# A change to a kernel

A Trainium2 kernel in raw Bass for eight cores. Each change is traced through the code before it is run; then its result is given, and at the end why.

## The inputs

The reference program's inputs, by name, type and shape, before any split over the cores:

~~~text
L0_attn_x: float32 [8, 2048, 1024]
L0_attn_W_in: float32 [1024, 3072]
L0_attn_b_in: float32 [3072]
L0_attn_k0: float32 [1, 1024, 128]
L0_attn_k1: float32 [1, 1024, 128]
L0_attn_gamma: float32 [1024]
L0_attn_beta: float32 [1024]
L0_attn_W_out: float32 [1024, 1024]
L0_attn_b_out: float32 [1024]
L0_ffn_enc_W: float32 [1024, 2048]
L0_ffn_enc_b: float32 [2048]
L0_ffn_s2c_W: float32 [2048, 64]
L0_ffn_s2c_b: float32 [64]
L0_ffn_rW1: float32 [64, 64]
L0_ffn_rb1: float32 [64]
L0_ffn_rW2: float32 [64, 8]
L0_ffn_rb2: float32 [8]
L0_ffn_We1: float32 [8, 64, 1024]
L0_ffn_be1: float32 [8, 1024]
L0_ffn_We2: float32 [8, 1024, 64]
L0_ffn_be2: float32 [8, 64]
L0_ffn_c2s_W: float32 [64, 2048]
L0_ffn_c2s_b: float32 [2048]
L0_ffn_dec_W: float32 [2048, 1024]
L0_ffn_dec_b: float32 [1024]
L0_ffn_ln_g: float32 [1024]
L0_ffn_ln_b: float32 [1024]
~~~

## The kernel

This version passes the check below. Parts that the changes do not touch are left out, as marked.

~~~python
import math
import numpy as np
import concourse.bass as bass
import concourse.mybir as mybir
from concourse.bass_utils import run_bass_kernel_spmd
F32 = mybir.dt.float32
BF16 = mybir.dt.bfloat16
Alu = mybir.AluOpType
Act = mybir.ActivationFunctionType
AX = mybir.AxisListType.X
D = 1024
CH = 128
TQ = 512
NTQ = TQ // CH
class Ticks:
# ... lines 16 to 27 left out
    def up(self, name, *key):
        return self._up(1, name, key)
    def dma(self, name, *key):
        return self._up(16, name, key)
    def at(self, name, *key):
        if self.known is None:
            return self.sem(name), 1
        return self.sem(name), self.known[name, key]
# ... lines 36 to 42 left out
def make_consts():
# ... lines 44 to 48 left out
    half = np.arange(128) % 64
# ... lines 50 to 76 left out
LATE = (2, 3, 0, 1)
# ... lines 78 to 80 left out
def in_turn(n):
    out = [(0, 1)]
    for g in range(n):
        out += [(g, 2), (g, 6), (g, 5), (g, 7)]
        if g + 1 < n:
            out.append((g + 1, 1))
        out += [(g, 4), (g, 3)]
# ... lines 88 to 98 stand in the diff
QUADS = {}
for _k in PROJ:
    for _g in range(2):
        QUADS[_k, _g, 0] = len(QUADS)
for _g in range(2):
    QUADS["out", _g, 0] = len(QUADS)
for _g in range(4):
    QUADS["enc", _g, 0] = len(QUADS)
for _g in range(2):
    for _j in range(2):
        QUADS["dec", _g, _j] = len(QUADS)
def chunk_order(NQ):
    out = []
# ... lines 112 to 118 stand in the diff
                    out += [(PROJ[i], 0, h, (j, s), 0) for i in range(3) for s in range(2) for j in range(2)]
                else:
                    out += [(PROJ[i], a, h, pr, 0) for i, pr in in_turn(3)]
# ... lines 122 to 128 stand in the diff
def _build(T, known):
    NQ = T // TQ
    nc = bass.Bass("TRN2", target_bir_lowering=False)
    ticks = Ticks(nc, known)
    up, dma, at, every = ticks.up, ticks.dma, ticks.at, ticks.all
# ... lines 134 to 140 left out
    tw = nc.dram_tensor("tw", [4 * len(QUADS), 128, K1], F32, kind="Internal").ap()
# ... lines 142 to 145 left out
    s_m = sb("s_m", 128, 11264)
    s_r2 = sb("s_r2", 128, 7168)
    s_u = sb("s_u", 128, 4096)
# ... lines 149 to 174 left out
    pb = [nc.alloc_psum_tensor("pb%d" % i, [128, 512], F32).ap() for i in range(8)]
    F_R, F_I, G_R, G_I, IDENT, JOIN = (s_cons[:, i * 128:(i + 1) * 128] for i in range(6))
    CHUNKS = chunk_order(NQ)
# ... lines 178 to 197 stand in the diff
    def xs(n):
        return s_cv[:, n * 1024:(n + 1) * 1024]
    s_lng, s_lnb, s_decb = xs(2), xs(3), xs(4)
# ... lines 201 to 206 left out
    def dst(kind, g, th, s):
        if kind == "x2":
            return blk(s_r2, 2 * th + g)[:, s * 512:(s + 1) * 512].rearrange("p (t c) -> p t c", c=256)
        if kind in ("v", "x1"):
# ... lines 211 to 216 stand in the diff
            return s_b2[:, 4 * g + 2 * s:4 * g + 2 * s + 2].unsqueeze(2).broadcast_to([128, 2, 256])
        if kind in ("v", "x1"):
# ... lines 219 to 224 left out
        if kind in PROJ:
# ... lines 226 to 238 left out
    def stat(name, t):
        o = (("ln12", "ln3", "ln4", "ln5", "ln6").index(name) * 4 + t) * 24
        return lambda lo, hi: s_st[:, o + lo:o + hi]
# ... lines 242 to 247 left out
    MHALF, ZERO = s_half[:, 0:2], s_half[:, 2:3]
# ... lines 249 to 252 left out
    def staging(m):
        return s_m[:, 4096 + m * 1024:][:, 0:1024] if m < 3 else blk(s_r2, 6)
    SUMMED = [("out", g, 0) for g in range(2)] + [("enc", g, 0) for g in range(4)]
    SUMMED += [("dec", g, j) for g in range(2) for j in range(2)]
    def blocks_in(eng, n):
        kind, g, sub = SUMMED[n]
        for m, (i, j) in enumerate(((0, 0), (0, 1), (1, 0), (1, 1))):
            eng.dma_start(as_chunk(home(n)[m]), quarter(kind, g, i, j, sub)).then_inc(*dma("tw_in", n, m))
    def sums_out(eng, n):
        b11, b12, b21, b22 = home(n)
        quad = QUADS[SUMMED[n]]
        eng.wait_ge(*at("qsum", n))
        for m, src in enumerate((b11, b22, b12, b21)):
            eng.dma_start(tw[4 * quad + m], src).then_inc(*dma("tw_out%d" % quad, m))
# ... lines 267 to 281 left out
    def sync_program(sp):
# ... lines 283 to 311 left out
        def rows(q, t):
            return dx[q * TQ + t * 128:q * TQ + (t + 1) * 128, :]
# ... lines 314 to 333 left out
        def gates_in(f, pair):
# ... lines 335 to 340 left out
            else:
                sp.wait_ge(*every("tw_out%d" % QUADS["enc", 3, 0]))
            for e in range(2):
                row = gdram[f % 2, 2 * pair + e:2 * pair + e + 1, :].broadcast_to([64, 512])
                sp.dma_start(s_g[64 * e:64 * e + 64, (pair % 2) * 512:(pair % 2 + 1) * 512], row
                             ).then_inc(*dma("gates%d" % (pair % 2), f, pair, e))
        sp.dma_start(IDENT, dcI[:, :]).then_inc(*dma("ident"))
        for t in range(NTQ):
            sp.dma_start(utile(t), rows(0, t)).then_inc(*dma("x%d" % t, 0))
# ... lines 350 to 369 stand in the diff
                    if f == 0 and i in (9, 17, 25):
                        sums_out(sp, 6 + (9, 17, 25).index(i))
                    load(("enc", f, g, pr, 0))
            for h in range(2):
                if a < NQ:
# ... lines 375 to 380 left out
                    else:
                        for i, (g, pr) in enumerate(in_turn(3)):
                            if a == 1 and h == 0 and i == 0:
                                sp.wait_ge(*every("tw_out%d" % QUADS[SUMMED[8]]))
# ... lines 385 to 412 left out
            if f >= 0:
                if a < NQ:
                    sp.wait_ge(*at("gate", a, 0, 3))
                    sp.wait_ge(*at("fwd", a, 0, 7))
                sp.wait_ge(*at("s2c", f))
                sp.dma_start(s_small[0:64, :], dw["L0_ffn_c2s_W"][:, 0:1024]
                             ).then_inc(*dma("c2sw", f, 0))
# ... lines 420 to 436 stand in the diff
                for i, (g, pr) in enumerate(side_by_side()):
                    if i == 0 and a < NQ:
                        sp.wait_ge(*at("inv", a, 1, 7))
                        if a + 1 < NQ:
# ... lines 441 to 450 stand in the diff
                        load(("dec", f, g, pr, sub))
                        if a < NQ and i == 9 and sub == 1:
                            sp.wait_ge(*at("c2s", f, 15))
                            sp.dma_start(s_small.rearrange("p (kc m) -> p kc m", m=64),
                                         dw["L0_ffn_s2c_W"].rearrange("(kc p) m -> p kc m", p=128)
                                         ).then_inc(*dma("s2cw", a))
# ... lines 457 to 464 stand in the diff
                             dw["L0_ffn_s2c_W"].rearrange("(kc p) m -> p kc m", p=128)).then_inc(*dma("s2cw", 0))
        for t in range(NTQ):
            sp.wait_ge(*every("x1out%d" % t))
            sp.wait_ge(*every("yout%d" % t))
    def tensor_program(pe):
        def product(kind, s, g, pr, bset, *waits):
# ... lines 471 to 473 left out
            for w in waits:
                pe.wait_ge(*w)
            if pr in READ_BEFORE:
                pe.wait_ge(*at("aev" if kind == "enc" and pr != 3 else "ev", kind, s, g, READ_BEFORE[pr]))
            for sub in range(nk // 4):
# ... lines 479 to 481 left out
                for c in range(2):
                    for kc in range(4):
                        ka = sub * 4 + kc
                        first = pr in OPENS and c == 0 and ka == 0
                        last = c == 1 and ka == nk - 1
# ... lines 487 to 500 left out
        def plain(i, h, s, j, th):
# ... lines 502 to 508 left out
            for c in range(2):
                for kc in range(4):
                    first, last = j == 0 and c == 0 and kc == 0, j == 1 and c == 1 and kc == 3
# ... lines 512 to 519 left out
            mm.then_inc(*up("mm", kind, 0, h, (j, s), th))
        def turn_xn(a, t, half):
            src = utile(t) if a == 0 else xs(t % 2)
            bank = pb[6 + half] if a == 0 else pb[7]
            if half == 0:
                pe.wait_ge(*at("app", "xn", a, t))
            if a == 0 and t:
                pe.wait_ge(*at("xn_dv" if half else "xn_at", a, t - 1, 4 * half + 3))
            elif a and half:
                pe.wait_ge(*at("xn_at", a, t, 3))
            elif a and t:
                pe.wait_ge(*at("xn_at", a, t - 1, 7))
            for k in range(4):
# ... lines 533 to 548 stand in the diff
            pe.wait_ge(*at("sig", f, g, th, s))
            for c in range(2):
                n = g * 4 + 2 * s + c
                mm = pe.matmul(pb[6][64 * c:64 * c + 64, th * 256:(th + 1) * 256],
# ... lines 553 to 557 left out
            else:
                mm.then_inc(*up("s2c_part", f, g, th, s))
# ... lines 560 to 661 left out
        def spectra(cj, half):
            pe.wait_ge(*at("taps_ev", 1, 1))
            if cj or half:
                pe.wait_ge(*at("kev", cj - (half == 0), 1 - half, 1))
            rhs = s_cv[:, 2048 + cj * 1024 + half * 512:][:, 0:512]
            pe.matmul(pb[4][:, :], F_R, rhs, start=True, stop=True)
            pe.matmul(pb[5][:, :], F_I, rhs, start=True, stop=True).then_inc(*up("kfwd", cj, half))
# ... lines 669 to 671 left out
            turn_xn(0, t, 1)
        for p in range(-1, NQ):
# ... lines 674 to 684 stand in the diff
                        else:
                            waits = (at("sig", f, g - 2, 1, 0), at("ev", *before, "C11"), at("ev", *before, "C12"))
                    elif g == 0:
                        waits = (at("xfS", f, {6: "S2", 5: "S1", 7: "S3", 3: "S4"}.get(pr, "S1")),)
                    product("enc", f, g, pr, g % 2, *waits)
# ... lines 690 to 695 stand in the diff
                            ready += 1
# ... lines 697 to 700 left out
            for h in range(2):
                if a == 0:
                    for n, (i, s, j, th) in enumerate(plain_slots()):
                        if n < 4 and h == 0:
                            pe.wait_ge(*at("xn_dv" if j else "xn_at", 0, 2 * th + 1, 4 * j + 3))
                        if j == 0 and th == 0 and (h or n >= 8):
                            ib, sb_ = divmod((i * 2 + s - 2) % 6, 2)
                            pe.wait_ge(*at("ev", PROJ[ib], 0, h if n >= 8 else 0, ("C21", "C22")[sb_]))
# ... lines 709 to 731 left out
                elif a < NQ:
                    for n, (g, pr) in enumerate(in_turn(3)):
                        kind = PROJ[g]
                        waits = ()
                        if pr == 1 and g < 2 and h == 0:
                            e = 2 + g
                            waits = (at("sig", f, e, 1, 0), at("ev", "enc", f, e, "C11"), at("ev", "enc", f, e, "C12"))
                        elif pr == 1 and g < 2:
                            waits = (at("relu", f, 15), at("mul", a, 0, 7))
                        elif pr == 1:
                            waits = (at("ev", "v", a, h, "C21"), at("ev", "v", a, h, "C12"))
                        elif g == 0 and h == 0:
                            waits = (at("xnS", a, {6: "S2", 5: "S1", 7: "S3", 3: "S4"}.get(pr, "S1")),)
# ... lines 745 to 783 left out
                elif f >= 0:
                    if h == 0:
                        pe.wait_ge(*at("gates_ev", f))
                    for n in range(18):
                        if n < 16:
                            first_layer(f, 16 * h + n)
# ... lines 790 to 796 stand in the diff
                            waits = (at("relu", f, 31), at("mul", a, 1, 7))
                        else:
                            waits = (at("mul", 0, 1, 7), at("ev", "x2", 0, 1, "C22"))
# ... lines 800 to 810 stand in the diff
                            inverse(a, 1, 6 + n)
# ... lines 812 to 819 left out
            if f >= 0:
                for n, (g, pr) in enumerate(side_by_side()):
                    waits = ()
                    if pr == 1:
                        waits = (at("c2s", f, 15),)
                        if a < NQ:
                            waits += (at("ev", "out", a, g, "C21"), at("ev", "out", a, g, "C11"),
                                      at("ev", "out", a, g, "C12"))
                        else:
                            waits += (at("relu", f, 31),)
                    elif g == 0 and pr in (6, 5, 7, 3):
                        waits = (at("dS", f, {6: "S2", 5: "S1", 7: "S3", 3: "S4"}[pr]),)
                    product("dec", f, g, pr, g, *waits)
# ... lines 833 to 840 stand in the diff
            sub = 1 if kind == "dec" else 0
            X, Y, Z = (part(pb[3 * bset + i]) for i in range(3))
            pr, th, c = {"a": (1, 0, 0), "C11": (2, 0, 0), "b": (6, 0, 1), "c": (7, 1, 1), "C22": (7, 1, 1),
# ... lines 844 to 849 left out
            if step in ("a", "b", "c"):
                dv.tensor_tensor(kept, X, bias(kind, g, th, c), Alu.add).then_inc(*up("ev", kind, s, g, step))
            elif step == "C21":
                dv.tensor_tensor(to, X, bias(kind, g, th, c), Alu.add).then_inc(*up("ev", kind, s, g, step))
            elif step == "C11":
                dv.tensor_tensor(to, kept, Y, Alu.add).then_inc(*up("ev", kind, s, g, step))
# ... lines 856 to 869 left out
        def stats(name, s, t, src):
            st = stat(name, t)
# ... lines 872 to 879 left out
            dv.tensor_scalar(st(20, 21), st(12, 13), -1.0, None, Alu.mult).then_inc(*up("st_" + name, s, t))
# ... lines 881 to 903 left out
                dv.tensor_tensor(T4, ring[1, 0], T2, Alu.subtract).then_inc(*up("tw", kind, h))
# ... lines 905 to 930 left out
        def gate(a, h, u):
# ... lines 932 to 936 left out
                dv.tensor_tensor(x1, pb[7][:, :], x1, Alu.mult).then_inc(*up("gate", a, h, u))
# ... lines 938 to 961 left out
        def choose(f):
# ... lines 963 to 977 left out
            dv.tensor_tensor(lg3, pr3, per_e(REC), Alu.mult).then_inc(*up("chosen", f))
        def sums(buf, size, name, key, which, blocks):
            for m in which:
                to, left, right, op = blocks[m]
                dv.drain()
                dv.tensor_tensor(blk(buf, to, size), blk(buf, left, size), blk(buf, right, size), op
# ... lines 984 to 997 stand in the diff
            f = NQ - 1
            for t in (0, 1):
                u, st = utile(t), stat("ln5", t)
# ... lines 1001 to 1003 left out
                if q == 3:
# ... lines 1005 to 1008 left out
                    dv.tensor_scalar(st(20, 21), st(12, 13), -1.0, None, Alu.mult).then_inc(*up("st_ln5", f, t))
        def last_affine(t):
            f, st, u = NQ - 1, stat("ln5", t), utile(t)
            dv.wait_ge(*at("rs_ln5", f, t))
            dv.wait_ge(*at("lngb", f - 1, 1))
            dv.scalar_tensor_tensor(u, u, st(20, 21), s_lng, Alu.add, Alu.mult)
            dv.drain()
# ... lines 1016 to 1021 stand in the diff
        dv.wait_ge(*at("gb", 1))
        for t in range(NTQ):
            to = blk(s_m, 2 * (t // 2) + 1)
            dv.wait_ge(*at("tp_xn", 0, t, 7))
            for kc in range(4, 8):
                dv.tensor_scalar(to[:, (kc - 4) * 256 + (t % 2) * 128:][:, 0:128],
                                 pb[7][:, (kc - 4) * 128:(kc - 3) * 128], s_gA[:, kc:kc + 1], s_bA[:, kc:kc + 1],
                                 Alu.mult, Alu.add).then_inc(*up("xn_dv", 0, t, kc))
# ... lines 1030 to 1036 stand in the diff
                    for what, t in after_slot(n):
                        if f >= 1 and what == "st5":
                            dv.wait_ge(*at("sigd", f - 1, t))
                            stats("ln5", f - 1, t, utile(t))
                        if f >= 1 and what == "st6":
                            dv.wait_ge(*at("aff", f - 1, t))
                            stats("ln6", f - 1, t, utile(t))
# ... lines 1044 to 1054 left out
            for h in range(2):
# ... lines 1056 to 1112 left out
                if f >= 0 and a < NQ:
                    for u in range(8):
                        mul(a, h, u)
                        if u >= 2:
                            gate(a, h, u - 2)
                        if u == 4:
                            weigh(f, 2 * h)
                    weigh(f, 2 * h + 1)
                elif f >= 0:
# ... lines 1122 to 1154 stand in the diff
                    if n == 2:
                        for t in (0, 1):
                            if a < NQ:
                                dv.wait_ge(*at("x1out%d" % t, a))
                                dv.wait_ge(*at("app", "ln4", a, t))
                            else:
                                dv.wait_ge(*at("yout%d" % t, f - 1))
                    if n == 8:
                        for t in (2, 3):
                            if a < NQ:
                                dv.wait_ge(*at("x1out%d" % t, a))
                                dv.wait_ge(*at("app", "ln4", a, t))
                            else:
                                dv.wait_ge(*at("yout%d" % t, f - 1))
# ... lines 1169 to 1178 stand in the diff
                                    dv.wait_ge(*every("tw_out%d" % QUADS[PROJ[i], h, 0]))
                    if 6 <= n <= 9 and a < NQ:
                        sums(s_r2, 1024, "xfS", a, (("S1", "S2", "S3", "S4")[n - 6],), SEVEN)
                    if a == NQ and n == 11:
                        for t in (2, 3):
                            dv.wait_ge(*at("sigd", f, t))
                            stats("ln5", f, t, utile(t))
                        last_part_stats(0)
                    if a == NQ and n == 12:
# ... lines 1188 to 1197 stand in the diff
                sums(s_r2, 1024, "xfS", 0, ("S1", "S2", "S3", "S4"), SEVEN)
# ... lines 1199 to 1204 stand in the diff
            ac.wait_ge(*at("rs_" + name, s, t))
            return ac.activation(to, src, Act.Identity, bias=st(18 + n, 19 + n), scale=st(16 + n, 17 + n))
        def xn_turned(a, t, half):
            for k in range(4):
                kc = 4 * half + k
                bank = pb[6 + half] if a == 0 else pb[7]
                to = blk(s_m, 2 * (t // 2) + half)[:, k * 256 + (t % 2) * 128:][:, 0:128]
# ... lines 1212 to 1219 stand in the diff
                ac.wait_ge(*at("tp_xf", a, t, 4 * half + 3))
                ac.copy(to, pb[6 + half].rearrange("p (c t) -> p c t", t=128)).then_inc(*up("xf_at", a, t, half))
        def kept_enc(f, g, step):
            n = {"a": 0, "b": 1, "c": 2}[step]
            ac.wait_ge(*at("mm", "enc", f, g, {"a": 1, "b": 6, "c": 7}[step], 0))
            ac.copy(tmp(g % 2, n), pb[3 * (g % 2)][:, :]).then_inc(*up("aev", "enc", f, g, step))
        def spikes(f, g, th, s):
            n = SPIKES.index((g, th, s))
            buf = blk(s_hb, n % 6, 512)
            if th == 1 and s == 0:
                ac.wait_ge(*at("mm", "enc", f, g, 4, 0))
                src = pb[3 * (g % 2)]
            else:
                ac.wait_ge(*at("ev", "enc", f, g, {(0, 0): "C11", (1, 1): "C22", (0, 1): "C12"}[th, s]))
# ... lines 1234 to 1257 left out
        def rows(q, t):
            return dy[q * TQ + t * 128:q * TQ + (t + 1) * 128, :]
        def store_x1(a, t):
            ac.wait_ge(*at("res1", a, t))
            ac.dma_start(rows(a, t), utile(t)).then_inc(*dma("x1out%d" % t, a))
        def z_of(a, t):
            ac.wait_ge(*at("z%d" % t, a))
            normed("ln12", a, t, utile(t), utile(t)).then_inc(*up("app", "z", a, t))
        def sigmoid_dec(f, t):
            ac.wait_ge(*at("ev", "dec", f, 1, "C21" if t >= 2 else "C12"))
            ac.activation(utile(t), utile(t), Act.Sigmoid, bias=ZERO).then_inc(*up("sigd", f, t))
# ... lines 1269 to 1273 left out
        def content(f):
            ac.wait_ge(*at("s2c", f))
# ... lines 1276 to 1281 stand in the diff
        def load(dst_, src, sem):
            ac.dma_start(dst_, src).then_inc(*dma(sem, dst_.tensor.name, dst_.offset))
        ac.wait_ge(*at("memset"))
        for t in range(NTQ):
            normed("ln12", 0, t, utile(t), utile(t), 1).then_inc(*up("app", "xn", 0, t))
# ... lines 1287 to 1290 left out
        for cj, k in enumerate(("L0_attn_k0", "L0_attn_k1")):
            load(s_cv[:, cj * 1024:(cj + 1) * 1024].rearrange("p (c t) -> p c t", t=128),
                 dw[k][0].rearrange("(c p) t -> p c t", p=128), "setup")
        load(s_cons[:, 256:512].rearrange("p (s b) -> p s b", b=128), dcG.rearrange("s p b -> p s b"), "setup")
        load(s_cons[:, 640:768], dcJ[:, :], "setup")
# ... lines 1296 to 1302 stand in the diff
                    if pr == 1:
                        kept_enc(f, g, "a")
# ... lines 1305 to 1315 left out
                    for what, t in after_slot(n):
                        if f >= 1 and what == "st5":
                            sigmoid_dec(f - 1, t)
                        if f >= 1 and what == "ap5":
                            normed("ln5", f - 1, t, utile(t), utile(t)).then_inc(*up("app", "ln5", f - 1, t))
                        if f >= 1 and what == "ap6":
                            normed("ln6", f - 1, t, utile(t), utile(t)).then_inc(*up("app", "ln6", f - 1, t))
                        if a < NQ and what == "ap12":
                            normed("ln12", a, t, xs(t % 2), xs(t % 2), 1).then_inc(*up("app", "xn", a, t))
# ... lines 1325 to 1342 stand in the diff
                    gates_out(f)
                if f >= 0:
# ... lines 1345 to 1370 stand in the diff
            u = utile(t)[:, lo:hi]
            ac.activation(u, u, Act.Sigmoid, bias=ZERO).then_inc(*up("sigq", f, t, q))
        for t in (2, 3):
            sigmoid_dec(f, t)
        for t in (0, 1):
# ... lines 1376 to 1387 stand in the diff
            if m == 0:
                gp.wait_ge(*at("tw_in", n, 3))
                gp.tensor_tensor(b11, b12, b11, Alu.subtract)
            if m == 1:
                gp.tensor_tensor(b12, b22, b12, Alu.subtract)
            if m == 2:
                gp.drain()
                gp.tensor_tensor(b22, b22, b11, Alu.subtract)
            if m == 3:
                gp.drain()
                gp.tensor_tensor(b21, b21, b22, Alu.subtract).then_inc(*up("qsum", n))
        def power(name, s, t):
            st = stat(name, t)
            k = 2 if name == "ln12" else 1
            gp.wait_ge(*at("st_" + name, s, t))
            gp.tensor_tensor(st(16, 16 + k), st(14, 14 + k), MHALF[:, 0:k], Alu.pow)
            gp.drain()
            gp.tensor_tensor(st(18, 18 + k), st(16, 16 + k), st(20, 21).broadcast_to([128, k]), Alu.mult
                             ).then_inc(*up("rs_" + name, s, t))
        def combine(a, h, u):
# ... lines 1408 to 1425 left out
            gp.tensor_tensor(m3, m2, zr, Alu.subtract).then_inc(*up("w", a, h, u))
            if i == 3 and a + 1 < NQ:
                z = blk(s_cv, u % 3, 2048).rearrange("p (m c) -> p m c", c=512)[:, 0:3:2, :]
                gp.dma_start(zcar[2 * h + cj], z).then_inc(*dma("spill%d%d" % (h, cj), a))
        def add_bout(a, t):
            gp.wait_ge(*at("app", "z", a, t))
            gp.wait_ge(*at("bo", a))
            gp.tensor_tensor(utile(t), utile(t), s_bias[:, :], Alu.add).then_inc(*up("bout", a, t))
        def affine(f, t):
            fl = f if f + 1 < NQ else f - 1
            gp.wait_ge(*at("app", "ln5", f, t))
            gp.wait_ge(*at("lngb", fl, 1))
# ... lines 1438 to 1445 stand in the diff
        def sum_dec(f, m):
            to, left, right, op = {"S1": (4, 2, 3, Alu.add), "S3": (2, 0, 2, Alu.subtract),
                                   "S2": (0, 4, 0, Alu.subtract), "S4": (1, 1, 0, Alu.subtract)}[m]
# ... lines 1449 to 1453 left out
        def load(dst_, src):
            gp.dma_start(dst_, src, allow_slow_non_contiguous=True).then_inc(*dma("setup2", dst_.tensor.name, dst_.offset))
# ... lines 1456 to 1458 left out
        for i, (to, name) in enumerate(((s_gA, "L0_attn_gamma"), (s_bA, "L0_attn_beta"))):
            gp.dma_start(to[:, :], dw[name].rearrange("(kc p) -> p kc", p=128), allow_slow_non_contiguous=True
                         ).then_inc(*dma("gb", i))
# ... lines 1462 to 1469 left out
        load(s_rb1[:, :], dw["L0_ffn_rb1"].unsqueeze(1))
        load(s_rb2[:, :], dw["L0_ffn_rb2"].unsqueeze(0).broadcast_to([128, 8]))
# ... lines 1472 to 1494 stand in the diff
                        if f >= 1 and what == "ap5":
                            affine(f - 1, t)
                        if f >= 1 and what == "st6":
                            power("ln6", f - 1, t)
# ... lines 1499 to 1505 left out
                if f == 0:
                    for m in range(4):
                        sum_part(9, m)
                for h in range(2):
                    for u in range(8):
# ... lines 1511 to 1528 stand in the diff
                gp.wait_ge(*at("mm", "dec", f, 1, 1, 1))
                sum_dec(f, "S2")
                gp.wait_ge(*at("mm", "dec", f, 1, 2, 1))
                sum_dec(f, "S4")
# ... lines 1533 to 1541 stand in the diff
        block.tensor(tensor_program)
        block.vector(vector_program)
# ... lines 1544 to 1564 left out
~~~

## The check

Each version is built for the chip and then run in the instruction-level simulator with its race detector on. The run must end, and the outputs must be finite and agree with the reference within bounds. A version can fail by a data race, a semaphore race, a deadlock, NaN or inf, wrong values, a read of memory that it has not written, or a refusal by the build. The simulator fills memory that was never written with NaN and refuses most reads of bytes that still belong to an earlier tile.

## Change 1, to the kernel above

~~~diff
--- before.py
+++ after.py
@@ -88,11 +88,16 @@
     return out
 def side_by_side():
     return [(g, p) for p in (1, 2, 6, 5, 7, 4, 3) for g in range(2)]
+def out_order():
+    return [(g, p) for p in (1, 5, 2, 6, 7, 4, 3) for g in range(2)]
+def enc_order():
+    out = [(0, 1), (0, 2), (1, 1), (1, 2), (0, 6), (0, 5), (0, 7), (1, 6), (0, 4), (0, 3), (1, 5), (1, 7)]
+    return out + [(2, 1), (1, 4), (1, 3)] + in_turn(4)[15:]
 def plain_slots():
     return [(i, s, j, th) for i in range(3) for s in range(2) for j in range(2) for th in range(2)]
 PROJ = ("v", "x1", "x2")
 SPIKES, SPIKE_SLOT = [], []
-for _n, (_g, _pr) in enumerate(in_turn(4)):
+for _n, (_g, _pr) in enumerate(enc_order()):
     if _pr in (2, 7, 4, 3):
         SPIKES.append((_g,) + {2: (0, 0), 7: (1, 1), 4: (1, 0), 3: (0, 1)}[_pr])
         SPIKE_SLOT.append(_n)
@@ -112,7 +117,7 @@
     for p in range(-1, NQ):
         f, a = p, p + 1
         if f >= 0:
-            out += [("enc", f, g, pr, 0) for g, pr in in_turn(4)]
+            out += [("enc", f, g, pr, 0) for g, pr in enc_order()]
         for h in range(2):
             if a < NQ:
                 if a == 0:
@@ -122,7 +127,7 @@
             if f >= 0:
                 out += [(w, f, 2 * h + i, 0, 0) for i in range(2) for w in ("we1", "we2")]
         if a < NQ:
-            out += [("out", a, g, pr, 0) for g, pr in side_by_side()]
+            out += [("out", a, g, pr, 0) for g, pr in out_order()]
         if f >= 0:
             out += [("dec", f, g, pr, j) for g, pr in side_by_side() for j in range(2)]
     return out
@@ -178,20 +183,21 @@
     SLOT = {key: n for n, key in enumerate(CHUNKS)}
     A_OF = {1: 0, 2: 1, 3: 6, 4: 3, 5: 4, 6: 5, 7: 2}
     A5_OF = {1: 0, 2: 1, 3: 1, 4: 3, 5: 4, 6: 0, 7: 2}
+    OUT_OF = {1: 2, 2: 3, 3: 3, 4: 1, 5: 4, 6: 2, 7: 0}
     def operand(kind, pr):
         if kind in PROJ:
             return s_m[:, A_OF[pr] * 1024:][:, 0:1024]
         if kind == "enc":
             return s_r2[:, A_OF[pr] * 1024:][:, 0:1024]
         if kind == "out":
-            return s_r2[:, A5_OF[pr] * 1024:][:, 0:1024]
+            return s_r2[:, OUT_OF[pr] * 1024:][:, 0:1024]
         return s_m[:, A5_OF[pr] * 2048:][:, 0:2048]
     def blk(buf, n, size=1024):
         return buf[:, n * size:(n + 1) * size]
     def v_of(h):
-        return s_m[:, 7168:9216] if h == 0 else s_u[:, 0:2048]
+        return s_m[:, 7168:9216] if h == 0 else s_u[:, 2048:4096]
     def x1_of(h):
-        return s_m[:, 9216:11264] if h == 0 else s_u[:, 2048:4096]
+        return s_m[:, 9216:11264] if h == 0 else s_u[:, 0:2048]
     s_small = s_m[:, 10240:11264]
     def utile(t):
         return s_u[:, t * D:(t + 1) * D]
@@ -211,6 +217,8 @@
             buf = (v_of if kind == "v" else x1_of)(g).rearrange("p (t d) -> p t d", d=512)
             return buf[:, 2 * th:2 * th + 2, s * 256:(s + 1) * 256]
         buf = s_u.rearrange("p (t d) -> p t d", d=D)
+        if kind == "out":
+            th = 1 - th
         return buf[:, 2 * th:2 * th + 2, g * 512 + s * 256:][:, :, 0:256]
     def bias(kind, g, th, s):
         if kind == "x2":
@@ -350,20 +358,20 @@
         for p in range(-1, NQ):
             f, a = p, p + 1
             if f >= 0:
-                for i, (g, pr) in enumerate(in_turn(4)):
+                for i, (g, pr) in enumerate(enc_order()):
                     if a < NQ and i in (1, 3, 14, 20):
                         t = (1, 3, 14, 20).index(i)
                         if t >= 2:
                             sp.wait_ge(*at("tp_xn", a, t - 2, 7))
                         else:
-                            sp.wait_ge(*at("tp_xf", f, t + 2, 7))
+                            sp.wait_ge(*at("tp_xf", f, t, 7))
                         sp.dma_start(xs(t % 2), rows(a, t)).then_inc(*dma("x%d" % t, a))
                     if f == 0 and i in (2, 11, 19):
                         n = (2, 11, 19).index(i)
                         if n:
                             sp.wait_ge(*every("tw_out%d" % QUADS[SUMMED[5 + n]]))
                         else:
-                            sp.wait_ge(*at("app", "ln4", 0, LATE[3]))
+                            sp.wait_ge(*at("app", "ln4", 0, 3))
                             for t in range(NTQ):
                                 sp.wait_ge(*at("x1out%d" % t, 0))
                         blocks_in(sp, 6 + n)
@@ -420,17 +428,17 @@
                 sp.dma_start(s_small[64:128, :], dw["L0_ffn_c2s_W"][:, 1024:2048]
                              ).then_inc(*dma("c2sw", f, 1))
             if a < NQ:
-                for i, (g, pr) in enumerate(side_by_side()):
+                for i, (g, pr) in enumerate(out_order()):
                     if i == 3:
                         sp.wait_ge(*at("ev", "x1", a, 1, "C12" if a else "C22"))
                         sp.dma_start(s_bias[:, :], dw["L0_attn_b_out"].unsqueeze(0).broadcast_to([128, 1024])
                                      ).then_inc(*dma("bo", a))
                         sp.wait_ge(*at("fwd", a, 1, 3))
-                        for t in range(2):
+                        for t in range(2, 4):
                             sp.dma_start(utile(t), rows(a, t)).then_inc(*dma("z%d" % t, a))
                     if i == 5:
                         sp.wait_ge(*at("fwd", a, 1, 7))
-                        for t in range(2, 4):
+                        for t in range(2):
                             sp.dma_start(utile(t), rows(a, t)).then_inc(*dma("z%d" % t, a))
                     load(("out", a, g, pr, 0))
             if f >= 0:
@@ -441,10 +449,10 @@
                             sp.wait_ge(*at("spill11", a))
                         sp.dma_start(s_decb, dw["L0_ffn_dec_b"].unsqueeze(0).broadcast_to([128, 1024])
                                      ).then_inc(*dma("decb", f))
-                        for n, t in enumerate(LATE):
-                            sp.dma_start(xs(n), rows(a, t)).then_inc(*dma("xr%d" % n, a))
+                        for t in range(NTQ):
+                            sp.dma_start(xs(t), rows(a, t)).then_inc(*dma("xr%d" % t, a))
                     if i == 9 and a < NQ:
-                        sp.wait_ge(*at("tp_xf", a, 1, 7))
+                        sp.wait_ge(*at("tp_xf", a, 3, 7))
                         for n, (to, name) in enumerate(((s_lng, "L0_ffn_ln_g"), (s_lnb, "L0_ffn_ln_b"))):
                             sp.dma_start(to, dw[name].unsqueeze(0).broadcast_to([128, 1024])).then_inc(*dma("lngb", f, n))
                     for sub in range(2):
@@ -457,8 +465,8 @@
             else:
                 sp.wait_ge(*at("inv", 0, 1, 7))
                 sp.wait_ge(*at("spill11", 0))
-                for n, t in enumerate(LATE):
-                    sp.dma_start(xs(n), rows(0, t)).then_inc(*dma("xr%d" % n, 0))
+                for t in range(NTQ):
+                    sp.dma_start(xs(t), rows(0, t)).then_inc(*dma("xr%d" % t, 0))
                 sp.wait_ge(*at("gate", 0, 0, 3))
                 sp.wait_ge(*at("fwd", 0, 0, 7))
                 sp.dma_start(s_small.rearrange("p (kc m) -> p kc m", m=64),
@@ -533,16 +541,15 @@
                 kc = 4 * half + k
                 pe.transpose(bank[:, k * 128:(k + 1) * 128], src[:, kc * 128:(kc + 1) * 128], IDENT
                              ).then_inc(*up("tp_xn", a, t, kc))
-        def turn_xf(a, n):
-            t = LATE[n]
+        def turn_xf(a, t):
             for half in range(2):
                 if half == 0:
                     pe.wait_ge(*at("app", "ln4", a, t))
-                if n:
-                    pe.wait_ge(*at("xf_at", a, LATE[n - 1], half))
+                if t:
+                    pe.wait_ge(*at("xf_at", a, t - 1, half))
                 for k in range(4):
                     kc = 4 * half + k
-                    pe.transpose(pb[6 + half][:, k * 128:(k + 1) * 128], xs(n)[:, kc * 128:(kc + 1) * 128], IDENT
+                    pe.transpose(pb[6 + half][:, k * 128:(k + 1) * 128], xs(t)[:, kc * 128:(kc + 1) * 128], IDENT
                                  ).then_inc(*up("tp_xf", a, t, kc))
         def s2c(f, g, th, s):
             buf = blk(s_hb, SPIKES.index((g, th, s)) % 6, 512)
@@ -674,11 +681,11 @@
             f, a = p, p + 1
             if f >= 0:
                 ready = 0
-                for n, (g, pr) in enumerate(in_turn(4)):
+                for n, (g, pr) in enumerate(enc_order()):
                     waits = ()
                     if pr == 1:
                         if g == 0:
-                            pe.wait_ge(*at("xf_at", f, LATE[3], 1))
+                            pe.wait_ge(*at("xf_at", f, 1, 1))
                         before = ("out", 0, g) if f == 0 and g < 2 else ("dec", f - 1, g) if g < 2 else ("enc", f, g - 2)
                         if g < 2:
                             waits = (at("ev", *before, "C21"), at("ev", *before, "C11"), at("ev", *before, "C12"))
@@ -690,6 +697,10 @@
                     if n == 0:
                         pe.wait_ge(*at("s2cw", f))
                         pe.wait_ge(*every("setup2"))
+                    if f == 0 and n in (1, 2):
+                        turn_xf(0, n + 1)
+                    if n == 3:
+                        pe.wait_ge(*at("xf_at", f, 3, 1))
                     if n >= 3:
                         while ready < len(SPIKES) and SPIKE_SLOT[ready] + 2 <= n:
                             s2c(f, *SPIKES[ready])
@@ -790,7 +801,7 @@
                         if n >= 2:
                             second_layer(f, 16 * h + n - 2)
             if a < NQ:
-                for n, (g, pr) in enumerate(side_by_side()):
+                for n, (g, pr) in enumerate(out_order()):
                     waits = ()
                     if n == 0:
                         if f >= 0:
@@ -800,11 +811,11 @@
                     elif g == 0 and pr in (6, 5, 7, 3):
                         waits = (at("yS", a, {6: "S2", 5: "S1", 7: "S3", 3: "S4"}[pr]),)
                     elif g == 0 and pr == 2:
+                        waits = (at("gate", a, 1, 7),)
+                    elif g == 0 and pr == 4:
                         waits = (at("gate", a, 1, 5),)
-                    elif g == 0 and pr == 4:
-                        waits = (at("gate", a, 1, 7),)
                     if g == 0 and pr == 1:
-                        pe.wait_ge(*at("gate", a, 0, 5))
+                        pe.wait_ge(*at("gate", a, 0, 7))
                     product("out", a, g, pr, g, *waits)
                     if f >= 0:
                         if n in (0, 1):
@@ -833,8 +844,8 @@
                     if a < NQ and 1 <= n <= 4:
                         turn_xf(a, n - 1)
             else:
-                for n in range(4):
-                    turn_xf(0, n)
+                for t in range(2):
+                    turn_xf(0, t)
     def vector_program(dv):
         def evict(kind, s, g, step):
             bset = PROJ.index(kind) % 2 if kind in PROJ else g % 2
@@ -984,14 +995,13 @@
                                  ).then_inc(*up(name, key, m))
         SEVEN = {"S1": (4, 2, 3, Alu.add), "S2": (5, 4, 0, Alu.subtract), "S3": (2, 0, 2, Alu.subtract),
                  "S4": (6, 1, 5, Alu.subtract)}
-        FIVE = {"S1": (4, 2, 3, Alu.add), "S3": (2, 0, 2, Alu.subtract), "S2": (0, 4, 0, Alu.subtract),
-                "S4": (1, 1, 0, Alu.subtract)}
+        FIVE = {"S1": (4, 0, 1, Alu.add), "S3": (0, 2, 0, Alu.subtract), "S2": (2, 4, 2, Alu.subtract),
+                "S4": (3, 3, 2, Alu.subtract)}
         STEPS = {1: ("a",), 2: ("C11",), 6: ("b",), 5: (), 7: ("c", "C22"), 4: ("C21",), 3: ("C12",)}
         def residual(a, t):
-            n = LATE.index(t)
             dv.wait_ge(*at("app", "ln3", a, t))
-            dv.wait_ge(*at("xr%d" % n, a))
-            dv.tensor_tensor(utile(t), utile(t), xs(n), Alu.add).then_inc(*up("res1", a, t))
+            dv.wait_ge(*at("xr%d" % t, a))
+            dv.tensor_tensor(utile(t), utile(t), xs(t), Alu.add).then_inc(*up("res1", a, t))
             dv.drain()
             stats("ln4", a, t, utile(t))
         def last_part_stats(q):
@@ -1016,6 +1026,11 @@
             dv.scalar_tensor_tensor(u, u, st(16, 17), s_lnb, Alu.mult, Alu.add)
             dv.drain()
             stats("ln6", f, t, u)
+        def last_norm(t):
+            f, st = NQ - 1, stat("ln6", t)
+            dv.wait_ge(*at("rs_ln6", f, t))
+            dv.tensor_scalar(utile(t), utile(t), st(20, 21), st(16, 17), Alu.add, Alu.mult
+                             ).then_inc(*up("last", t))
         for t in range(NTQ):
             dv.wait_ge(*at("x%d" % t, 0))
             stats("ln12", 0, t, utile(t))
@@ -1030,7 +1045,7 @@
         for p in range(-1, NQ):
             f, a = p, p + 1
             if f >= 0:
-                for n, (g, pr) in enumerate(in_turn(4)):
+                for n, (g, pr) in enumerate(enc_order()):
                     for step in STEPS[pr]:
                         if step in ("C11", "C22", "C12"):
                             evict_enc(f, g, step)
@@ -1122,33 +1137,39 @@
                     weigh(f, 2 * h)
                     weigh(f, 2 * h + 1)
             if a < NQ:
+                sums(s_r2, 1024, "yS", a, ("S1",), FIVE)
                 if f >= 0:
                     gate(a, 1, 6)
                     gate(a, 1, 7)
-                sums(s_r2, 1024, "yS", a, ("S1", "S3"), FIVE)
+                sums(s_r2, 1024, "yS", a, ("S3",), FIVE)
                 dv.wait_ge(*at("mm", "out", a, 1, 1, 0))
                 sums(s_r2, 1024, "yS", a, ("S2",), FIVE)
                 dv.wait_ge(*at("w", a, 1, 4))
-                for n, (g, pr) in enumerate(side_by_side()):
+                for n, (g, pr) in enumerate(out_order()):
                     if n == 0:
-                        for t in (0, 1):
+                        for t in (2, 3):
                             dv.wait_ge(*at("bout", a, t))
                     if n == 8:
-                        for t in (2, 3):
+                        for t in (0, 1):
                             dv.wait_ge(*at("bout", a, t))
                     for step in STEPS[pr]:
                         evict("out", a, g, step)
-                    if n == 3:
+                    if n == 5:
                         sums(s_r2, 1024, "yS", a, ("S4",), FIVE)
                     if n == 11:
                         dv.drain()
-                        for t in (2, 3):
+                        for t in (0, 1):
                             stats("ln3", a, t, utile(t))
+                    if n == 12 and a == 0:
+                        residual(0, 0)
                 dv.drain()
-                for t in (0, 1):
+                if a == 0:
+                    residual(0, 1)
+                for t in (2, 3):
                     stats("ln3", a, t, utile(t))
-                for t in (2, 3):
-                    residual(a, t)
+                if a:
+                    for t in (0, 1):
+                        residual(a, t)
             if f >= 0:
                 dv.wait_ge(*at("decb", f if a < NQ else f - 1))
                 for n, (g, pr) in enumerate(side_by_side()):
@@ -1169,10 +1190,10 @@
                     for step in STEPS[pr]:
                         evict("dec", f, g, step)
                     if n == 0 and a < NQ:
-                        for t in (0, 1):
+                        for t in (2, 3):
                             residual(a, t)
                     if n == 6 and a < NQ:
-                        dv.wait_ge(*at("xf_at", a, LATE[3], 1))
+                        dv.wait_ge(*at("xf_at", a, 3, 1))
                         if a == 0:
                             for i in range(3):
                                 for h in range(2):
@@ -1188,10 +1209,12 @@
                         for t in (2, 3):
                             last_affine(t)
                         last_part_stats(1)
+                        for t in (2, 3):
+                            last_norm(t)
             else:
-                for t in (0, 1):
+                for t in (2, 3):
                     residual(0, t)
-                dv.wait_ge(*at("xf_at", 0, LATE[3], 1))
+                dv.wait_ge(*at("xf_at", 0, 3, 1))
                 for i in range(3):
                     for h in range(2):
                         dv.wait_ge(*every("tw_out%d" % QUADS[PROJ[i], h, 0]))
@@ -1199,6 +1222,8 @@
         last_part_stats(3)
         for t in (0, 1):
             last_affine(t)
+        for t in (0, 1):
+            last_norm(t)
     def scalar_program(ac):
         def normed(name, s, t, to, src, n=0):
             st = stat(name, t)
@@ -1212,8 +1237,7 @@
                 ac.wait_ge(*at("tp_xn", a, t, 4 * half + 3))
                 ac.activation(to, bank[:, k * 128:(k + 1) * 128], Act.Identity, bias=s_bA[:, kc:kc + 1],
                               scale=s_gA[:, kc:kc + 1]).then_inc(*up("xn_at", a, t, kc))
-        def xf_turned(a, n):
-            t = LATE[n]
+        def xf_turned(a, t):
             for half in range(2):
                 to = blk(s_r2, 2 * (t // 2) + half).rearrange("p (c q) -> p c q", q=256)
                 to = to[:, :, (t % 2) * 128:(t % 2 + 1) * 128]
@@ -1276,6 +1300,14 @@
             ac.copy(s_tmp[:, :], pb[6][:, :]).then_inc(*up("part", f))
             ac.wait_ge(*at("join", f))
             ac.activation(s_cont[:, :], pb[7][:, :], Act.Identity, bias=s_s2cb[:, 0:1]).then_inc(*up("cont", f))
+        def proj_sums_out(i, h):
+            quad = QUADS[PROJ[i], h, 0]
+            ac.wait_ge(*at("tw", PROJ[i], h))
+            for m in range(4):
+                ac.dma_start(tw[4 * quad + m], staging(m)).then_inc(*dma("tw_out%d" % quad, m))
+        def blocks_when_free(n):
+            ac.wait_ge(*every("tw_out%d" % QUADS[SUMMED[n - 1]]))
+            blocks_in(ac, n)
         def gates_out(f):
             ac.wait_ge(*at("gates_ev", f))
             ac.dma_start(gdram[f % 2], s_tmp[0:8, :]).then_inc(*dma("gdram", f))
@@ -1296,7 +1328,7 @@
         for p in range(-1, NQ):
             f, a = p, p + 1
             if f >= 0:
-                for n, (g, pr) in enumerate(in_turn(4)):
+                for n, (g, pr) in enumerate(enc_order()):
                     if f == 0 and n == 0:
                         ac.wait_ge(*every("setup2"))
                         ac.wait_ge(*every("tw_out%d" % QUADS[SUMMED[5]]))
@@ -1325,18 +1357,24 @@
                         if a < NQ and what in ("turn0", "turn1"):
                             xn_turned(a, t, int(what[4]))
             for h in range(2):
-                if a == 0:
-                    for i in range(3):
-                        n = 3 * h + i
-                        if n:
-                            ac.wait_ge(*every("tw_out%d" % QUADS[SUMMED[n - 1]]))
-                        blocks_in(ac, n)
-                        if n < 5:
-                            sums_out(ac, n)
-                        ac.wait_ge(*at("tw", PROJ[i], h))
-                        quad = QUADS[PROJ[i], h, 0]
-                        for m in range(4):
-                            ac.dma_start(tw[4 * quad + m], staging(m)).then_inc(*dma("tw_out%d" % quad, m))
+                if a == 0 and h == 0:
+                    blocks_in(ac, 0)
+                    sums_out(ac, 0)
+                    proj_sums_out(0, 0)
+                    blocks_when_free(1)
+                    proj_sums_out(1, 0)
+                    sums_out(ac, 1)
+                    proj_sums_out(2, 0)
+                    blocks_when_free(2)
+                if a == 0 and h == 1:
+                    sums_out(ac, 2)
+                    proj_sums_out(0, 1)
+                    blocks_when_free(3)
+                    sums_out(ac, 3)
+                    proj_sums_out(1, 1)
+                    blocks_when_free(4)
+                    proj_sums_out(2, 1)
+                    sums_out(ac, 4)
                 if f >= 0 and h == 0:
                     content(f)
                     route(f)
@@ -1345,26 +1383,35 @@
                     for n in range(16):
                         relu(f, 16 * h + n)
                         if h == 1 and a < NQ and n == 13:
-                            for t in (0, 1):
+                            for t in (2, 3):
                                 z_of(a, t)
+            if a < NQ:
+                for t in ((2, 3, 0, 1) if f < 0 else (0, 1)):
+                    z_of(a, t)
             if f < 0:
+                blocks_when_free(5)
                 sums_out(ac, 5)
-            if a < NQ:
-                for t in ((0, 1, 2, 3) if f < 0 else (2, 3)):
-                    z_of(a, t)
             if f >= 0:
                 ac.wait_ge(*at("join_of", f))
                 ac.copy(s_tmp[:, :], pb[6][:, :]).then_inc(*up("of2", f))
                 for n in range(8):
                     spikes_c2s(f, n)
             if a < NQ:
-                for t in LATE:
+                for t in ((0, 1) if a == 0 else range(NTQ)):
                     normed("ln3", a, t, utile(t), utile(t)).then_inc(*up("app", "ln3", a, t))
-                for t in LATE:
+                for t in (0, 1):
                     store_x1(a, t)
-                    normed("ln4", a, t, xs(LATE.index(t)), utile(t)).then_inc(*up("app", "ln4", a, t))
-                for n in range(4):
-                    xf_turned(a, n)
+                    normed("ln4", a, t, xs(t), utile(t)).then_inc(*up("app", "ln4", a, t))
+                if a == 0:
+                    for t in (2, 3):
+                        normed("ln3", a, t, utile(t), utile(t)).then_inc(*up("app", "ln3", a, t))
+                    for t in (0, 1):
+                        xf_turned(a, t)
+                for t in (2, 3):
+                    store_x1(a, t)
+                    normed("ln4", a, t, xs(t), utile(t)).then_inc(*up("app", "ln4", a, t))
+                for t in ((2, 3) if a == 0 else range(NTQ)):
+                    xf_turned(a, t)
         f = NQ - 1
         def sigmoid_part(t, q, lo, hi, *done):
             ac.wait_ge(*at("ev", "dec", f, *done))
@@ -1376,12 +1423,8 @@
             sigmoid_part(t, 0, 0, 256, 0, "C11")
         for t in (0, 1):
             sigmoid_part(t, 1, 256, 768, 0, "C12")
-        for t in (2, 3):
-            normed("ln6", f, t, utile(t), utile(t)).then_inc(*up("app", "ln6", f, t))
         for t in (0, 1):
             sigmoid_part(t, 2, 768, 1024, 1, "C12")
-        for t in (0, 1):
-            normed("ln6", f, t, utile(t), utile(t)).then_inc(*up("app", "ln6", f, t))
     def gpsimd_program(gp):
         def sum_part(n, m):
             b11, b12, b21, b22 = home(n)
@@ -1438,8 +1481,12 @@
             gp.tensor_tensor(utile(t), utile(t), s_lng, Alu.mult)
             gp.drain()
             gp.tensor_tensor(utile(t), utile(t), s_lnb, Alu.add).then_inc(*up("aff", f, t))
+        def last_power(name, t):
+            st = stat(name, t)
+            gp.wait_ge(*at("st_" + name, NQ - 1, t))
+            gp.tensor_tensor(st(16, 17), st(14, 15), MHALF[:, 0:1], Alu.pow).then_inc(*up("rs_" + name, NQ - 1, t))
         def store_y(f, t):
-            gp.wait_ge(*at("app", "ln6", f, t))
+            gp.wait_ge(*(at("app", "ln6", f, t) if f + 1 < NQ else at("last", t)))
             gp.wait_ge(*at("x1out%d" % t, f))
             gp.dma_start(dy[f * TQ + t * 128:f * TQ + (t + 1) * 128, :], utile(t), accum_op=Alu.add
                          ).then_inc(*dma("yout%d" % t, f))
@@ -1472,23 +1519,23 @@
         for e in range(2):
             load(s_be2[64 * e:64 * e + 64, :], dw["L0_ffn_be2"].rearrange("(pair e) m -> e m pair", e=2)[e])
             load(s_s2cb[64 * e:64 * e + 64, :], dw["L0_ffn_s2c_b"].unsqueeze(1))
-        for n in range(3):
+        for n in range(2):
             for m in range(4):
                 sum_part(n, m)
         for u in range(8):
             combine(0, 0, u)
-            if u in (0, 1, 4, 5):
-                sum_part(3 + u // 4, 2 * (u % 4))
-                sum_part(3 + u // 4, 2 * (u % 4) + 1)
+            if u in (0, 1, 5, 6):
+                sum_part(2 + u // 5, 2 * (u % 5))
+                sum_part(2 + u // 5, 2 * (u % 5) + 1)
         for u in range(8):
             combine(0, 1, u)
-            if u < 2:
-                sum_part(5, 2 * u)
-                sum_part(5, 2 * u + 1)
+            if u in (3, 4):
+                sum_part(4, 2 * (u - 3))
+                sum_part(4, 2 * (u - 3) + 1)
         for p in range(-1, NQ):
             f, a = p, p + 1
             if f >= 0:
-                for n in range(len(in_turn(4))):
+                for n in range(len(enc_order())):
                     for what, t in after_slot(n):
                         if f >= 1 and what == "st5":
                             power("ln5", f - 1, t)
@@ -1511,18 +1558,26 @@
                         if a < NQ:
                             combine(a, h, u)
                             if h == 1 and u >= 6:
-                                add_bout(a, u - 6)
+                                add_bout(a, u - 4)
             if a < NQ:
-                for t in ((2, 3) if f >= 0 else (0, 1, 2, 3)):
+                for t in ((0, 1) if f >= 0 else (2, 3, 0, 1)):
                     add_bout(a, t)
+            if a == 0:
+                for m in range(4):
+                    sum_part(5, m)
             if a < NQ:
-                for t in LATE:
+                for t in ((0, 1) if a == 0 else range(NTQ)):
                     power("ln3", a, t)
             if f >= 0:
                 gp.wait_ge(*at("c2s", f, 15))
                 sum_dec(f, "S1")
+            if a == 0:
+                for t in (0, 1):
+                    power("ln4", 0, t)
+                for t in (2, 3):
+                    power("ln3", 0, t)
             if a < NQ:
-                for t in LATE:
+                for t in ((2, 3) if a == 0 else range(NTQ)):
                     power("ln4", a, t)
             if f >= 0:
                 sum_dec(f, "S3")
@@ -1533,9 +1588,9 @@
         f = NQ - 1
         for ts in ((2, 3), (0, 1)):
             for t in ts:
-                power("ln5", f, t)
+                last_power("ln5", t)
             for t in ts:
-                power("ln6", f, t)
+                last_power("ln6", t)
             for t in ts:
                 store_y(f, t)
     with nc.Block() as block:
~~~

### Trace

1. Hunks in order.
- `out_order`, `enc_order` added; SPIKES/SPIKE_SLOT and `chunk_order` follow them.
- `OUT_OF` replaces `A5_OF` for "out" in s_r2; `v_of(1)` and `x1_of(1)` swap halves of s_u; `dst` flips th for "out".
- SP: enc loop order, `tp_xf` wait indices, z tiles 2,3 before 0,1, `xs(t)` instead of LATE.
- PE: `turn_xf(a, t)`; enc now starts after `xf_at` of tile 1; for f == 0 the turns of tiles 2 and 3 move into enc slots 1 and 2; out-phase gate waits change.
- DVE: FIVE, S1 before gates 6 and 7, tile order of ln3 and residual, `last_norm`.
- ACT: order of weight sums, z, ln3, ln4 and turned copies; final ln6 removed.
- GpSimd: `sum_part` timing, `add_bout` order, `last_power`, `store_y` wait.

2. Is `enc_order` a permutation? `in_turn(4)` holds 28 entries, and entries 0 to 14 are all seven products of g=0 and g=1 plus (2,1). The new list has 12 + 3 entries covering that same set, then `[15:]`. Chunks, loads and products all enumerate the same list, so the ring keys agree.

3. Are the out operands consistent with the flipped halves? OUT_OF gives A11=2, A12=3, A22=1. FIVE gives S1 = 0+1 into 4, S3 = 2-0 into 0, S2 = 4-2 into 2 and S4 = 3-2 into 3. This is the old scheme with row halves exchanged, and `th = 1 - th` returns results to the right tiles. Whether `bias` for "out" flips too lies in lines left out.

4. In-place writes of those sums: S2 overwrites block 2, read by pr 1; `dv.wait_ge(*at("mm", "out", a, 1, 1, 0))` orders it after both g. S4 overwrites block 3, read by pr 2; it is issued at n == 5, which is (1,2), after that slot's C11 eviction has waited for the product. S3 overwrites block 0, read earlier only by S1 on DVE, and `sums` drains first. The gate waits fit: blocks 2 and 3 wait for gate 7, and block 1 waits for gate (1,5).

5. pr 5 now writes its bank at slots 2 and 3 rather than 6 and 7. Could an older reader remain? Slot 2 waits for yS S1, which DVE issues after every `mul`, gate (1,5) and `weigh` of that phase. The DVE readers printed are therefore behind it.

6. GpSimd weight sums at p = -1: after combine(0,0,0), `sum_part(2, 0)` needs tw_in 2, which ACT issues after tw("x2",0). Formerly the same point ran `sum_part(3, 0)`, which needed tw_in 3, issued by ACT later still. Slots u=5,6 give sum 3, parts 0 to 3, needing tw("v",1); formerly u=4 needed that already, with fewer combines done. Slots (1,3) and (1,4) serve sum 4. No new cycle appears there.

7. Phase p = -1 tail. DVE stats ln3 of tiles 0,1 at n=11 lead to GpSimd `power`, ACT ln3 of tile 0, then `residual(0, 0)` after slot 12's eviction. PE slot 13 needs S4 (n=5) and the earlier g=1 evictions, not the residual, so SP can finish its loads and issue xr. ACT then stores and norms 0,1, runs ln3 for 2,3, copies turned 0,1, norms 2,3, and waits in `xf_turned(0, 2)` for PE. At the end of this phase PE issues only `for t in range(2): turn_xf(0, t)`.

8. PE at p = 0, f = 0, slot by slot.
- n=0, (0,1): `pe.wait_ge(*at("xf_at", f, 1, 1))` plus the evictions of ("out",0,0). ACT supplies xf_at of tile 1 after the turns of step 7. The product runs. Then s2cw and setup2 are waited for.
- n=1, (0,2): pr is not 1 and g is 0, so the branch taken is `elif g == 0:` with `{6: "S2", 5: "S1", 7: "S3", 3: "S4"}.get(pr, "S1")`. For pr = 2 the lookup falls to the default, "S1". `product` is thus called with the wait `at("xfS", 0, "S1")`, before any matmul of the slot.
- Only after that product comes `if f == 0 and n in (1, 2): turn_xf(0, n + 1)`, so the turn of tile 2 is at n=1 and that of tile 3 at n=2.

The new order intends slots 0 to 3 to use only blocks 0 and 1, yet slot 1 still carries a wait for a sum over blocks 2 and 3.

9. Who increments xfS for key 0, "S1"? `sums` does `up(name, key, m)`. In the dec loop the call has key a with `a < NQ` inside `if f >= 0`, so its key is at least 1. The only producer for key 0 is the p = -1 else branch: `sums(s_r2, 1024, "xfS", 0, ("S1", "S2", "S3", "S4"), SEVEN)`. Before it stands `dv.wait_ge(*at("xf_at", 0, 3, 1))`. DVE runs its program in order, so S1 cannot precede that wait.

10. Who increments xf_at(0,3,1)? ACT, in `xf_turned(0, 3)`, after `ac.wait_ge(*at("tp_xf", a, t, 4 * half + 3))`. With t=3 and half=1 that is tp_xf(0,3,7), incremented by the last transpose of `turn_xf(0, 3)`. Its only call for a = 0 is now PE slot n=2. The dec-loop calls need `a < NQ` with f >= 0, so their a is at least 1.

11. The circle: PE slot 1 waits for xfS S1; DVE must first pass xf_at(0,3,1); ACT must first pass tp_xf(0,3,7), and even earlier tp_xf for tile 2; PE would issue both only after slot 1's product. A wait on PE holds every later instruction of its program: the Trainium skill, in its PSUM page, says matmuls start and complete in program order and that the only reordering is the LDWEIGHTS pull-ahead. Transposes are matmuls in that mode, so none can slip past.

12. Could the semaphore reach its value otherwise? `at` returns `self.known[name, key]`, a count recorded for that increment. For f = 0 no earlier xfS increment exists, since p = 0 is the first phase with any xf sums. The wait is not satisfiable.

13. Remaining places. SP at i == 2 waits for ln4 of tile 3 and all x1out, none of which needs PE slot 1. `last_norm` computes (u + st20) times st16, after rs_ln6, and `store_y` waits for "last", which DVE increments; st 18 is not needed there, so `last_power` may omit it. `tp_xf(f, t, 7)` before the loads into xs(0) and xs(1) matches tile t now lying in xs(t). The waits for v and x1 of h=1 on the swapped s_u halves are left out of the print.

14. Weighing: the cycle of steps 8 to 11 is met on every schedule, early in p = 0, and rests wholly on printed lines. The unseen `bias` and s_u waits could only matter beside it; a race there is merely possible. The forecast is a deadlock among PE, DVE and ACT at enc slot 1 of f = 0.

Verdict before the run: it deadlocks (chance of passing: 3 in 100).

### Result

The version deadlocked.

~~~text
DeadlockException: Deadlock detected!
simulate(): machine quiescent with 5 timeline(s) still parked — deadlock:
  Core 0: PE waits for DVE, DVE waits for ACT, ACT waits for PE.
  Core 0: PE is stuck at I-920 (EventSemaphore, just before kernel.py:496): xfS (Sem129) is 0 and must be >= 1. DVE I-7296 (TensorTensor, kernel.py:994) would add 1, but comes 8 instructions after I-7288, where DVE is stuck; 15 more instructions would add to it.
  Core 0: DVE is stuck at I-7288 (EventSemaphore, just after kernel.py:891): xf_at (Sem126) is 4 and must be >= 8. ACT I-9607 (TensorCopy, kernel.py:1245) would add 1, but comes 1 instruction after I-9606, where ACT is stuck; 27 more instructions would add to it.
  Core 0: ACT is stuck at I-9606 (EventSemaphore, just before kernel.py:1245): tp_xf (Sem125) is 16 and must be >= 20. PE I-932 (Matmult, kernel.py:552) would add 1, but comes 12 instructions after I-920, where PE is stuck; 111 more instructions would add to it.
  Core 0: PL is stuck at I-11257 (EventSemaphore, just before kernel.py:1446): st_ln12 (Sem156) is 4 and must be >= 5. DVE I-7314 (TensorScalarPtr, kernel.py:891) would add 1, but comes 26 instructions after I-7288, where DVE is stuck; 11 more instructions would add to it.
  Core 0: SP is stuck at I-12216 (EventSemaphore, just before kernel.py:319): mm (Sem106) is 63 and must be >= 64. PE I-929 (Matmult, kernel.py:496) would add 1, but comes 9 instructions after I-920, where PE is stuck; 390 more instructions would add to it.
~~~

## Trying a fix

Steps 8 to 11 found this fault: PE at I-920 wants `xfS` 1, DVE at I-7288 wants `xf_at` 8, and ACT at I-9606 wants `tp_xf` 20, due from PE I-932. Product (0, 2) reads only block 1, so the repair must drop its default S1 wait.

~~~diff
--- before.py
+++ after.py
@@ -692,5 +692,5 @@
                         else:
                             waits = (at("sig", f, g - 2, 1, 0), at("ev", *before, "C11"), at("ev", *before, "C12"))
-                    elif g == 0:
+                    elif g == 0 and pr != 2:
                         waits = (at("xfS", f, {6: "S2", 5: "S1", 7: "S3", 3: "S4"}.get(pr, "S1")),)
                     product("enc", f, g, pr, g % 2, *waits)
~~~

Block 1 is complete at `xf_at` of tile 1, waited for in slot 0, and no SEVEN sum writes it. PE then reaches both turns, which free ACT and DVE. Banks 6 and 7 stay guarded by the wait at slot 3. The remaining risk is an unseen `READ_BEFORE` entry for product 2, or another fault that the deadlock hid among the many reordered phases; the printed waits show neither. Chance of passing: 85 in 100.

The patched version passed the check.

The run confirms the cure: slot 1 no longer waits for work behind itself, and all of the reordering is kept. It clears the `READ_BEFORE` doubt, which rested on left-out lines, in the simulator only; the patched version was not run on a chip. For (0, 4) the default "S1" remains, though no SEVEN sum writes block 3. That wait adds nothing, since (0, 6) has already waited for the later "S2".

## Why change 1 failed

The deciding rule, from the code and the message, is that an engine's wait cannot be met by work behind it in its own program. The defaulting line also stood in the kernel before the change, but there all four turns ran in p = -1, before the enc loop. By the order rule of the PSUM page that step 11 cites, a chip would hang too (not run).

The trace in hindsight. The trace's forecast was right, and by the real cause. Step 11's "even earlier tp_xf for tile 2" is where ACT stands.

One reason is false: step 12 says "p = 0 is the first phase with any xf sums", but, as step 9 itself found, DVE issues the first xf sums in the else branch at the end of p = -1. Its conclusion stands, because those sums are the first xfS increments and lie behind the wait for `xf_at(0, 3, 1)`.

Step 12's "no earlier xfS increment exists" is confirmed by the message. Step 4's claim that the C11 eviction waits for its product, step 6's "No new cycle appears there" and the doubts on `bias` and the s_u halves in steps 3 and 13 rest on left-out lines. The patched version keeps those lines and passed, which clears them in the simulator only.

To carry over. When work that feeds a wait is moved into a loop behind one of its slots, list every wait of that slot and the earlier ones, defaults of a `.get` included, and follow each to its producer to see whether it needs the moved work.
